# A change to a kernel

A Trainium2 kernel in Tile for eight cores. Each change is traced through the code before it is run; then its result is given, and at the end why.

## The inputs

From the reference program:

~~~python
kernel_name = 'mk_adaln_d2_jaxref_r8_f7acf5'
~~~

The reference program's inputs, by name, type and shape, before any split over the cores:

~~~text
L0_attn_x: bfloat16 [2, 1024, 256]
L0_attn_Wq: bfloat16 [256, 256]
L0_attn_bq: bfloat16 [256]
L0_attn_Wk: bfloat16 [256, 256]
L0_attn_bk: bfloat16 [256]
L0_attn_Wv: bfloat16 [256, 256]
L0_attn_bv: bfloat16 [256]
L0_ffn_gate_w: bfloat16 [64, 256]
L0_ffn_gu_w: bfloat16 [64, 128, 256]
L0_ffn_dp_w: bfloat16 [64, 256, 64]
L0_ffn_sh_gate_w: bfloat16 [64, 256]
L0_ffn_sh_up_w: bfloat16 [64, 256]
L0_ffn_sh_down_w: bfloat16 [256, 64]
L0_ffn_sh_gate1_w: bfloat16 [1, 256]
L0_c: bfloat16 [2, 256]
L0_wmod: bfloat16 [256, 1536]
L1_attn_W_query: bfloat16 [256, 256]
L1_attn_W_key: bfloat16 [256, 256]
L1_attn_W_value: bfloat16 [256, 256]
L1_attn_W_out: bfloat16 [256, 256]
L1_attn_b_out: bfloat16 [256]
L1_ffn_W_q: bfloat16 [256, 128]
L1_ffn_keys: bfloat16 [2, 64, 64]
L1_ffn_down_embed: bfloat16 [512, 256]
L1_ffn_up_embed: bfloat16 [512, 256]
L1_ffn_gate_w: bfloat16 [256, 1024]
L1_ffn_up_w: bfloat16 [256, 1024]
L1_ffn_down_w: bfloat16 [1024, 256]
L1_c: bfloat16 [2, 256]
L1_wmod: bfloat16 [256, 1536]
~~~

## The kernel

This version passes the check below. Parts that the changes do not touch are left out, as marked.

~~~python
import numpy as np
import ml_dtypes
from concourse import mybir
import concourse.bass as bass
F32 = mybir.dt.float32
BF = mybir.dt.bfloat16
FH = mybir.dt.float16
AF = mybir.ActivationFunctionType
ALU = mybir.AluOpType
AX = mybir.AxisListType
ALL = ("core_a", "core_b", "hbm")
GROUPS = [list(range(8))]
# ... lines 13 to 18 left out
def _token_of_slot():
    m = np.arange(128)
    return 2 * (m % 64) + m // 64
def kernel(tc, ins, outs):
    nc = tc.nc
    out = outs[0]
    V, S, G, PE = nc.vector, nc.scalar, nc.gpsimd, nc.tensor
    tok = _token_of_slot()
    diag_neg = np.where(tok[None, :] > tok[:, None], -1e30, 0.0).astype(ml_dtypes.bfloat16)
    diag_negT = np.ascontiguousarray(diag_neg.T)
# ... lines 29 to 34 stand in the diff
    augb_d = nc.inline_tensor(aug_np, name="aug_tab")
    wd = [nc.dram_tensor(f"wd{b}", [8, 1024], FH) for b in range(2)]
# ... lines 37 to 48 stand in the diff
        V.memset(warm[:], 0.0)
        S.activation(warm[:], warm[:], AF.Exp)
        junk = sb.tile([1, 64], FH, name="junk")
        ngate = [0]
        def gate(ap):
            i = ngate[0]
            ngate[0] += 1
            nc.sync.dma_start(out=junk[0:1, i:i + 1], in_=ap)
# ... lines 57 to 60 left out
        xo = sb.tile([128, 2, 256], BF, name="xo")
        xv = ins["L0_attn_x"].rearrange("b (p t) f -> t p b f", t=2)
        nc.sync.dma_start(out=xo[0:64], in_=xv[0])
        nc.scalar.dma_start(out=xo[64:128], in_=xv[1])
        rows = sb.tile([8, 256], BF, name="rows")
        V.memset(rows[:], 0.0)
        identh = sb.tile([128, 128], FH, name="identh")
        nc.scalar.dma_start(out=identh[:], in_=identh_d[:])
        cst = sb.tile([128, 384], BF, name="cst")
        nc.sync.dma_start(out=cst[:], in_=consts_d[:])
        ident, dneg, dnegT = cst[:, 0:128], cst[:, 128:256], cst[:, 256:384]
# ... lines 72 to 106 left out
        late = {}
        def loads_4():
            for i, nm in enumerate(("query", "key", "value")):
                nc.sync.dma_start(out=wqkv[:, :, i, :], in_=ins["L1_attn_W_" + nm].rearrange("(t p) c -> p t c", p=128))
            nc.sync.dma_start(out=w1[:], in_=ins["L1_wmod"].rearrange("(t p) c -> p t c", p=128))
            late["wo"] = kt_load("wo", ins["L1_attn_W_out"], 256)
            late["wqn"] = kt_load("wqn", ins["L1_ffn_W_q"], 128)
            for h in range(2):
                nc.sync.dma_start(out=keys[64 * h:64 * h + 64], in_=ins["L1_ffn_keys"].rearrange("t d k -> d t k"))
            nc.sync.dma_start(out=den[:], in_=ins["L1_ffn_down_embed"].rearrange("(t p) h -> p t h", p=128))
            late["gw1"] = kt_load("gw1", ins["L1_ffn_gate_w"], 1024)
            late["uw1"] = kt_load("uw1", ins["L1_ffn_up_w"], 1024)
# ... lines 119 to 131 stand in the diff
        V.memset(zrow[:], 0.0)
        mhalf = sb.tile([128, 2], F32, name="mhalf")
        V.memset(mhalf[:], -0.5)
        colsp = small(BF)
        for t in range(2):
            PE.transpose(colsp[:, 8 * t:8 * t + 8], rows[0:8, 128 * t:128 * t + 128], ident[0:8, 0:8])
        cols = sb.tile([128, 2, 8], F32, name="cols")
        V.tensor_copy(cols[:].rearrange("p t c -> p (t c)"), colsp[:, 0:16])
        ct = sb.tile([128, 2, 4], F32, name="ct")
        S.activation(ct[:], cols[:, :, 0:4], AF.Tanh, scale=0.5)
        sc = sb.tile([128, 2, 4], F32, name="sc")
        V.scalar_tensor_tensor(out=sc[:], in0=ct[:], scalar=1.0, in1=cols[:, :, 0:4], op0=ALU.add, op1=ALU.mult)
        sch = sb.tile([128, 2, 4], FH, name="sch")
        V.tensor_scalar(out=sch[:], in0=sc[:], scalar1=0.5, scalar2=None, op0=ALU.mult)
# ... lines 146 to 149 left out
        modc = [None, None]
        modg = [sb.tile([128, 2, 2, 256], F32, name=f"modg{L}") for L in range(2)]
        def mod_cols(L, lo, hi, t):
            p = small()
            for blk in range(lo, hi):
                for kt in range(2):
                    PE.matmul(p[:, 2 * blk:2 * blk + 2], wmod[L][:, kt, 128 * blk:128 * blk + 128],
                              sch[:, kt, 2 * L:2 * L + 2], start=(kt == 0), stop=(kt == 1))
            V.tensor_copy(t[:, lo:hi, :].rearrange("p a b -> p (a b)"), p[:, 2 * lo:2 * hi])
            V.tensor_scalar(out=t[:, lo + 2:lo + 4, :], in0=t[:, lo + 2:lo + 4, :], scalar1=1.0, scalar2=None, op0=ALU.add)
        def mod_prep(L, parts=((0, 4), (6, 10))):
            if modc[L] is None:
                modc[L] = sb.tile([128, 12, 2], F32, name=f"modc{L}")
            for lo, hi in parts:
                mod_cols(L, lo, hi, modc[L])
        def mod_gates(L, which=(0, 1)):
            t = modg[L]
            for gi in which:
                p = small()
# ... lines 169 to 172 left out
                a = wk.tile([128, 512], F32, name="mga", tag="f512", bufs=3)
                s = wk.tile([128, 512], F32, name="mgs", tag="f512", bufs=3)
                S.activation(a[:], p[:], AF.Abs)
                V.tensor_scalar(out=s[:], in0=p[:], scalar1=0.0, scalar2=2.0, op0=ALU.is_ge, op1=ALU.mult)
                V.tensor_scalar(out=a[:], in0=a[:], scalar1=0.25, scalar2=None, op0=ALU.max)
                V.scalar_tensor_tensor(out=t[:, gi].rearrange("p b f -> p (b f)"), in0=s[:], scalar=-1.0, in1=a[:],
                                       op0=ALU.add, op1=ALU.mult)
        def layernorm(x_ap, name):
            st = wk.tile([128, 6], F32, name="lnst")
            V.bn_stats(out=st[:], in_=x_ap)
            mv = wk.tile([128, 2], F32, name="lnmv")
            V.bn_aggr(out=mv[:], in_=st[:])
            ve = wk.tile([128, 1], F32, name="lnve")
            V.tensor_scalar(out=ve[:], in0=mv[:, 1:2], scalar1=1e-5, scalar2=None, op0=ALU.add)
            rs = wk.tile([128, 1], F32, name="lnrs")
            G.tensor_tensor(out=rs[:], in0=ve[:], in1=mhalf[:, 0:1], op=ALU.pow)
            n = wk.tile([128, 256], FH, name="lnn")
            V.tensor_scalar(out=n[:], in0=x_ap, scalar1=mv[:, 0:1], scalar2=rs[:], op0=ALU.subtract, op1=ALU.mult)
            return n
        def normT(n, L, which, b, name, natural=False):
            p = small(FH)
            for kt in range(2):
                PE.transpose(p[:, 128 * kt:128 * kt + 128], n[:, 128 * kt:128 * kt + 128], identh[:])
            hT = wk.tile([128, 2, 128], FH, name=name)
            so, co = (0, 2) if which == 0 else (6, 8)
            for kt in range(2):
                o = hT[:, kt, :]
                i = p[:, 128 * kt:128 * kt + 128]
                if natural:
                    o = o.rearrange("p (u t) -> p t u", t=2)
                    i = i.rearrange("p (t u) -> p t u", t=2)
                if kt == 0:
                    S.activation(o, i, AF.Identity, bias=modc[L][:, so + kt, b:b + 1], scale=modc[L][:, co + kt, b:b + 1])
                else:
# ... lines 207 to 217 stand in the diff
        xg = [sb.tile([128, 256], F32, name=f"xg{b}") for b in range(2)]
# ... lines 219 to 234 stand in the diff
                for m in range(2):
                    PE.transpose(p[:, 256 * m + 128 * kt:256 * m + 128 * kt + 128], wkk[:, kt, 128 * m:128 * m + 128], ident)
            V.tensor_copy(wkT[:].rearrange("p a b -> p (a b)"), p[:, 0:512])
        def stage_aq(b):
            hT = wk.tile([128, 2, 128], FH, name="hTa", tag="t16", bufs=8)
            for kt in range(2):
                V.tensor_scalar(out=hT[:, kt, :], in0=hTa[b][:, 128 * kt:128 * kt + 128], scalar1=modc[0][:, 2 + kt, b:b + 1],
                                scalar2=modc[0][:, kt, b:b + 1], op0=ALU.mult, op1=ALU.add)
            q1 = wk.tile([128, 2, 128], FH, name="q1a", tag="t16", bufs=8)
            p = small()
            for m in range(2):
                for kt in range(2):
                    PE.matmul(p[:, 128 * m:128 * m + 128], wq[:, kt, 128 * m:128 * m + 128], hT[:, kt, :],
                              start=(kt == 0), stop=(kt == 1))
            V.tensor_scalar(out=q1[:, 0, :], in0=p[:, 0:128], scalar1=cols[:, 0, 4:5], scalar2=None, op0=ALU.add)
            S.activation(q1[:, 1, :], p[:, 128:256], AF.Identity, bias=cols[:, 1, 4:5])
            q2 = wk.tile([128, 2, 128], FH, name="q2a", tag="t16", bufs=8)
            p = small()
            for m in range(2):
                for kt in range(2):
                    PE.matmul(p[:, 128 * m:128 * m + 128], wkT[:, kt, 128 * m:128 * m + 128], q1[:, kt, :],
                              start=(kt == 0), stop=(kt == 1))
            V.tensor_scalar(out=q2[:, 0, :], in0=p[:, 0:128], scalar1=modc[0][:, 2, b:b + 1], scalar2=None, op0=ALU.mult)
            S.activation(q2[:, 1, :], p[:, 128:256], AF.Identity, scale=modc[0][:, 3, b:b + 1])
            QTs.append(q2)
        def stage_ag(b):
            sab = wk.tile([128, 2, 128], FH, name="sab", tag="t16", bufs=8)
            V.tensor_copy(sab[:], modc[0][:, 0:2, b:b + 1].to_broadcast([128, 2, 128]))
            p = small()
            PE.matmul(p[:, 0:256], ones1[:], bvrow[:, 0:256], start=True, stop=False)
            for kt in range(2):
# ... lines 266 to 290 stand in the diff
                V.tensor_copy(PT[:, 4 * c:4 * c + 4].rearrange("p a b -> p (a b)"), pt[:, 512 * c:512 * c + 512])
            ds = wk.tile([128, 1], F32, name="dsa")
            V.tensor_tensor(out=ds[:], in0=dn[:, 0:1], in1=dn[:, 1:2], op=ALU.add)
            rd = wk.tile([128, 1], F32, name="rda")
            V.reciprocal(out=rd[:], in_=ds[:])
            for m in range(2):
                for k in range(8):
                    PE.matmul(yp[:, 128 * m:128 * m + 128], NN[b][:, k, 128 * m:128 * m + 128], PT[:, k, :], start=(k == 0), stop=(k == 7))
            pn = wk.tile([128, 2, 128], FH, name="pna", tag="t16", bufs=8)
            V.tensor_scalar(out=pn[:, 0, :], in0=yp[:, 0:128], scalar1=modc[0][:, 2, b:b + 1], scalar2=None, op0=ALU.mult)
            S.activation(pn[:, 1, :], yp[:, 128:256], AF.Identity, scale=modc[0][:, 3, b:b + 1])
            y2 = small()
# ... lines 303 to 305 left out
            V.scalar_tensor_tensor(out=t[:], in0=y2[:, 0:256], scalar=rd[:], in1=modg[0][:, 0, b, :], op0=ALU.mult, op1=ALU.mult)
            V.tensor_tensor(out=x1[b][:], in0=t[:], in1=xg[b][:], op=ALU.add)
        gT = sb.tile([128, 2, 4, 2, 2, 64], BF, name="gT")
# ... lines 309 to 314 left out
        def prep_router():
            p = small(BF, 1024)
            for kt in range(2):
                PE.transpose(p[:, 64 * kt:64 * kt + 64], gwn[:, 128 * kt:128 * kt + 128], ident[0:64, 0:64])
            V.tensor_copy(gwT[:].rearrange("p a b -> p (a b)"), p[:, 0:128])
        def prep_experts():
            i = 0
            for kt in range(2):
                for q in range(2):
                    p = small(BF, 1024)
                    for e in range(4):
                        PE.transpose(p[:, 128 * e:128 * e + 128], gun[:, 4 * q + e, 128 * kt:128 * kt + 128], ident)
                    for jj in range(2):
                        o = gT[:, kt, 2 * q + jj].rearrange("p g e i -> p e g i")
                        src = p[:, 256 * jj:256 * jj + 256].rearrange("p (e g i) -> p e g i", e=2, g=2)
                        if i % 2 == 0:
                            V.tensor_copy(o, src)
                        else:
                            S.copy(o, src)
                        i += 1
            dpn2 = sb.tile([128, 2, 512], BF, name="dpn2")
            for t in range(2):
                G.tensor_copy(dpn2[:, t, :].rearrange("p (e i) -> p e i", e=8), dpn[:, :, t, :])
            for t in range(2):
                p = small(BF, 1024)
                for j in range(4):
                    PE.transpose(p[:, 128 * j:128 * j + 128], dpn2[:, t, 128 * j:128 * j + 128], ident)
                if t == 0:
                    V.tensor_copy(dT[:, :, :, t], p[:, 0:512].rearrange("p (j q) -> p j q", j=4))
                else:
                    S.copy(dT[:, :, :, t], p[:, 0:512].rearrange("p (j q) -> p j q", j=4))
            p = small(BF, 1024)
            for kt in range(2):
                PE.transpose(p[:, 128 * kt:128 * kt + 128], shn[:, 128 * kt:128 * kt + 128], ident)
                PE.transpose(p[0:64, 256 + 128 * kt:384 + 128 * kt], shdn[:, kt, :], ident)
# ... lines 350 to 357 stand in the diff
            p = small(BF, 1024)
            wqT = sb.tile([128, 256], BF, name="wqT")
            for kt in range(2):
                PE.transpose(p[:, 128 * kt:128 * kt + 128], late["wqn"][:, kt, :], ident)
            S.copy(wqT[:], p[:, 0:256])
            ph = [small(), small()]
            for kt in range(2):
                for t in range(2):
                    for h in range(2):
                        c0 = 128 * kt + 64 * t
                        PE.matmul(ph[h][:, c0:c0 + 64], wqT[64 * h:64 * h + 64, 128 * kt:128 * kt + 128],
                                  keys[64 * h:64 * h + 64, t, :], start=True, stop=True)
            for h in range(2):
                S.copy(Mk[:].rearrange("p a b c -> p (a b) c")[:, :, 64 * h:64 * h + 64], ph[h][:, 0:256].rearrange("p (a c) -> p a c", c=64))
            for kt in range(2):
                p = small(BF, 1024)
                for q in range(4):
                    PE.transpose(p[:, 128 * q:128 * q + 128], den[:, q, 128 * kt:128 * kt + 128], ident)
                S.copy(deT[:, kt, :], p[:, 0:512])
        Wb = [sb.tile([128, 4, 1024], FH, name=f"Wb{b}") for b in range(2)]
        shp = [sb.tile([64, 128], FH, name=f"shp{b}") for b in range(2)]
        hT2s = []
        def stage_b(b):
# ... lines 381 to 387 stand in the diff
            lg = wk.tile([128, 64], F32, name="lg")
            V.tensor_copy(lg[:], p[:, 0:64])
            m8 = wk.tile([128, 8], F32, name="m8")
            V.max(out=m8[:], in_=lg[:])
            nm = wk.tile([128, 1], F32, name="nmb")
            V.tensor_scalar(out=nm[:], in0=m8[:, 0:1], scalar1=-1.0, scalar2=None, op0=ALU.mult)
            e = wk.tile([128, 64], F32, name="eb")
            S.activation(e[:], lg[:], AF.Exp, bias=nm[:])
            w = wk.tile([128, 64], F32, name="wb_")
            ws = wk.tile([128, 1], F32, name="wsb")
            V.scalar_tensor_tensor(out=w[:], in0=lg[:], scalar=m8[:, 7:8], in1=e[:], op0=ALU.is_ge, op1=ALU.mult, accum_out=ws[:])
            rw = wk.tile([128, 1], F32, name="rwb")
            V.reciprocal(out=rw[:], in_=ws[:])
            wh = wk.tile([128, 64], FH, name="whb")
            V.tensor_scalar(out=wh[:], in0=w[:], scalar1=rw[:], scalar2=None, op0=ALU.mult)
            pw = small(FH)
# ... lines 404 to 411 stand in the diff
        def stage_bs(b):
            hT = hT2s[b]
            p = small()
            for i in range(3):
                for kt in range(2):
                    lhs = g1b[:, kt, :] if i == 2 else shT[:, kt, 64 * i:64 * i + 64]
                    PE.matmul(p[0:64, 128 * i:128 * i + 128], lhs, hT[:, kt, :], start=(kt == 0), stop=(kt == 1))
            sg = wk.tile([64, 128], F32, name="sgb")
            S.activation(sg[:], p[0:64, 256:384], AF.Tanh, scale=0.5)
            sl = wk.tile([64, 128], F32, name="slb")
            S.activation(sl[:], p[0:64, 0:128], AF.Tanh, scale=0.5)
            t1 = wk.tile([64, 128], F32, name="tshb1")
            V.scalar_tensor_tensor(out=t1[:], in0=sl[:], scalar=1.0, in1=p[0:64, 0:128], op0=ALU.add, op1=ALU.mult)
            t = wk.tile([64, 128], F32, name="tshb")
            V.scalar_tensor_tensor(out=t[:], in0=sg[:], scalar=1.0, in1=t1[:], op0=ALU.add, op1=ALU.mult)
            V.scalar_tensor_tensor(out=shp[b][:], in0=p[0:64, 128:256], scalar=0.25, in1=t[:], op0=ALU.mult, op1=ALU.mult)
        part = NN
        RB = NT
        x2 = xg
        def stage_c(b):
# ... lines 432 to 447 stand in the diff
                    dp = small()
                    for r2 in range(2):
                        for j in range(4):
                            PE.matmul(dp[:, 256 * r2:256 * r2 + 256], inter[:, j, 128 * (rr + r2):128 * (rr + r2) + 128],
# ... lines 452 to 458 stand in the diff
            for r in range(8):
                PE.matmul(p[:, 0:256], identh[:], RB[b][:, r, :], start=False, stop=(r == 7))
            t = wk.tile([128, 256], F32, name="t2", tag="tf")
            V.tensor_tensor(out=t[:], in0=p[:, 0:256], in1=modg[0][:, 1, b, :], op=ALU.mult)
            V.tensor_tensor(out=x2[b][:], in0=t[:], in1=x1[b][:], op=ALU.add)
        Qd = [sb.tile([64, 8, 128], FH, name=f"Qd{b}") for b in range(2)]
        Kd = [sb.tile([64, 8, 128], FH, name=f"Kd{b}") for b in range(2)]
# ... lines 466 to 542 stand in the diff
            for kt in range(2):
                PE.transpose(p[:, 128 * kt:128 * kt + 128], cf[:, 128 * kt:128 * kt + 128], identh[:])
            cT = wk.tile([128, 2, 128], FH, name="cTd", tag="t16", bufs=8)
            V.tensor_copy(cT[:].rearrange("p a b -> p (a b)"), p[:, 0:256])
            po = small()
            PE.matmul(po[:, 0:256], ones1[:], bvrow[:, 256:512], start=True, stop=False)
            for kt in range(2):
                PE.matmul(po[:, 0:256], cT[:, kt, :], late["wo"][:, kt, :], start=False, stop=(kt == 1))
            t = wk.tile([128, 256], F32, name="t3", tag="tf")
            V.tensor_tensor(out=t[:], in0=po[:, 0:256], in1=modg[1][:, 0, b, :], op=ALU.mult)
            V.tensor_tensor(out=x3[b][:], in0=t[:], in1=x2[b][:], op=ALU.add)
        H4 = [HT[b][:].rearrange("p a c -> p (a c)").rearrange("p (k c) -> p k c", k=2) for b in range(2)]
        hT4s = []
        ysum = []
        def stage_e1(b):
# ... lines 558 to 564 stand in the diff
        sA = [sb.tile([128, 512], F32, name=f"sA{b}") for b in range(2)]
        def slots(hT, kt):
# ... lines 567 to 585 stand in the diff
            for kt in range(2):
                V.tensor_copy(hs[:, kt, :].rearrange("p (t u) -> p t u", t=2), slots(hT, kt))
                PE.matmul(pa[:], hs[:, kt, :], deT[:, kt, :], start=(kt == 0), stop=(kt == 1))
            th = wk.tile([128, 512], F32, name="the2", tag="thc", bufs=3)
            S.activation(th[:], pa[:], AF.Tanh, scale=0.5)
            V.scalar_tensor_tensor(out=sA[b][:], in0=th[:], scalar=1.0, in1=pa[:], op0=ALU.add, op1=ALU.mult)
        pidv = V.snap(pid) if False else pid
        def stage_e3(b):
            rp = small()
            for t in range(2):
                hsel = wk.tile([128, 2, 64], FH, name="hsel")
                V.tensor_copy(hsel[:], H4[t][:, :, bass.ds(512 * b + 64 * pid, 64)])
# ... lines 598 to 606 left out
            nm = wk.tile([128, 2], F32, name="nme")
            for t in range(2):
                V.max(out=t8[:, t, :], in_=rr[:, t, :])
            V.tensor_scalar(out=nm[:], in0=t8[:, :, 0], scalar1=-1.0, scalar2=None, op0=ALU.mult)
            for t in range(2):
                S.activation(ex[:, t, :], rr[:, t, :], AF.Exp, bias=nm[:, t:t + 1])
                S.activation(e8[:, t, :], t8[:, t, :], AF.Exp, bias=nm[:, t:t + 1])
            cmb = wk.tile([128, 8, 8], F32, name="cmbe")
            V.tensor_tensor(out=cmb[:], in0=e8[:, 0, :].unsqueeze(2).to_broadcast([128, 8, 8]),
                            in1=e8[:, 1, :].unsqueeze(1).to_broadcast([128, 8, 8]), op=ALU.mult)
# ... lines 617 to 619 left out
            V.tensor_reduce(out=Z[:], in_=top[:], op=ALU.add, axis=AX.X)
            rz = wk.tile([128, 1], F32, name="rze")
            z2 = wk.tile([128, 1], F32, name="z2e")
            V.tensor_scalar(out=z2[:], in0=Z[:], scalar1=2.0, scalar2=None, op0=ALU.mult)
            V.reciprocal(out=rz[:], in_=z2[:])
            E = wk.tile([128, 8, 64], F32, name="Ee", tag="f512", bufs=3)
            V.tensor_tensor(out=E[:], in0=ex[:, 0, 0:8].unsqueeze(2).to_broadcast([128, 8, 64]),
                            in1=ex[:, 1, :].unsqueeze(1).to_broadcast([128, 8, 64]), op=ALU.mult)
            Ef = E[:].rearrange("p a b -> p (a b)")
            W = wk.tile([128, 512], F32, name="We", tag="f512", bufs=3)
            sw = wk.tile([128, 1], F32, name="swe")
            V.scalar_tensor_tensor(out=W[:], in0=Ef, scalar=top[:, 7:8], in1=Ef, op0=ALU.is_ge, op1=ALU.mult, accum_out=sw[:])
            dz = wk.tile([128, 1], F32, name="dze")
            V.tensor_tensor(out=dz[:], in0=Z[:], in1=sw[:], op=ALU.subtract)
            V.tensor_tensor(out=W[:, 511:512], in0=W[:, 511:512], in1=dz[:], op=ALU.add)
            a = wk.tile([128, 512], FH, name="ae", tag="slc", bufs=3)
            V.scalar_tensor_tensor(out=a[:], in0=W[:], scalar=rz[:], in1=sA[b][:], op0=ALU.mult, op1=ALU.mult)
            pt = small(FH)
            for q in range(4):
                PE.transpose(pt[:, 128 * q:128 * q + 128], a[:, 128 * q:128 * q + 128], identh[:])
            aT = wk.tile([128, 4, 128], FH, name="aTe")
            S.copy(aT[:].rearrange("p a b -> p (a b)"), pt[:])
            y = small()
            for blk in range(8):
                PE.matmul(y[:, 0:256], mid[b][:, blk, :], dw1[:, blk, :], start=(blk == 0), stop=False)
            for q in range(4):
                PE.matmul(y[:, 0:256], aT[:, q, :], ue[:, q, :], start=False, stop=(q == 3))
            t = wk.tile([128, 256], F32, name="t4", tag="tf")
            V.tensor_tensor(out=t[:], in0=y[:, 0:256], in1=modg[1][:, 1, b, :], op=ALU.mult)
# ... lines 649 to 660 stand in the diff
        gate(NN[1][0:1, 0, 0:1])
        gate(NT[1][0:1, 0, 0:1])
        loads_3()
        stage_a_wk()
        mod_prep(0, ((0, 4),))
        stage_aq(0)
        stage_aq(1)
# ... lines 668 to 679 left out
        gate(HT[1][0:1, 0, 0:1])
# ... lines 681 to 701 left out
~~~

## The check

Each version is built for the chip and then run in the instruction-level simulator with its race detector on. The run must end, and the outputs must be finite and agree with the reference within bounds. A version can fail by a data race, a semaphore race, a deadlock, NaN or inf, wrong values, a read of memory that it has not written, or a refusal by the build. The simulator fills memory that was never written with NaN and refuses most reads of bytes that still belong to an earlier tile. Tile gives a tile its slot at its first write; tiles of one tag take their slots in the order in which the code first writes them, while other ready work may be reordered; a deadlock over slots is found when the kernel is built. The race detector takes semaphore waits and drains, with what follows from them, as order. Queue order serves between TensorE's matmuls and transposes, except in the row-tile case below; on another engine it does not order a compute instruction's write after an earlier compute instruction's read, whatever the distance. It also counts as data races, when nothing orders them, two engines on one PSUM bank and 32-partition quadrant, reads included; two matmuls from different row tiles of one tiling mode into one bank and quadrant; and two Pool instructions in which different Q7 cores both read or both write the same 16 partitions, the cores being counted from each operand's start partition. A wait on an engine's compute instruction covers its earlier compute instructions. Most reads of SBUF or PSUM bytes last written under another tensor's name are refused, padding included.

## Change 1, to the kernel above

~~~diff
--- before.py
+++ after.py
@@ -29,6 +29,10 @@
     ident_np = np.eye(128).astype(ml_dtypes.bfloat16)
     consts = np.concatenate([ident_np, diag_neg, diag_negT], axis=1)
     consts_d = nc.inline_tensor(consts, name="consts_tab")
+    mw_np = np.zeros((128, 15 * 128), ml_dtypes.bfloat16)
+    mw_np[:, 896:1024] = diag_neg
+    mw_np[:, 1024:] = -1e30
+    mw_d = nc.inline_tensor(mw_np, name="mask_tab")
     identh_d = nc.inline_tensor(np.eye(128).astype(np.float16), name="identh_tab")
     aug_np = np.zeros((128, 1), np.float32)
     aug_np[[80, 112], 0] = 1.0
@@ -37,12 +41,10 @@
     with (
         tc.sbuf_pool(name="sb", bufs=1) as sb,
         tc.sbuf_pool(name="wk", bufs=2) as wk,
-        tc.psum_pool(name="psb", bufs=2) as psb,
-        tc.psum_pool(name="pss", bufs=4) as pss,
+        tc.psum_pool(name="pss", bufs=7) as pss,
+        tc.psum_pool(name="psa", bufs=1) as psa,
         tc.manual_schedule(engines={mybir.EngineType.SP}),
     ):
-        def big(dt=F32, n=1024):
-            return psb.tile([128, n], dt, name="big", tag="big")
         def small(dt=F32, n=512):
             return pss.tile([128, n], dt, name="small", tag="small")
         warm = sb.tile([128, 2], F32, name="warm")
@@ -119,13 +121,10 @@
             nc.sync.dma_start(out=dw1[:], in_=ins["L1_ffn_down_w"].rearrange("(t p) h -> p t h", p=128))
             nc.sync.dma_start(out=ue[:], in_=ins["L1_ffn_up_embed"].rearrange("(t p) h -> p t h", p=128))
         pid = V.partition_id()
+        pid_sp = nc.sync.partition_id()
         HT = [sb.tile([128, 8, 256], FH, name=f"HT{b}") for b in range(2)]
-        mw = HT[1][:].rearrange("p a c -> p (a c)").bitcast(BF)[:, 0:1920]
-        G.memset(mw[:, 0:896], 0.0)
-        G.memset(mw[:, 1024:1920], -1e30)
-        V.tensor_copy(mw[:, 896:1024], dneg)
         mask0 = sb.tile([128, 1024], BF, name="mask0")
-        V.tensor_copy(mask0[:], mw[:, bass.ds((7 - pid) * 128, 1024)])
+        nc.sync.dma_start(out=mask0[:], in_=mw_d[:, bass.ds((7 - pid_sp) * 128, 1024)])
         ones1 = sb.tile([1, 128], BF, name="ones1")
         V.memset(ones1[:], 1.0)
         zrow = sb.tile([1, 512], BF, name="zrow")
@@ -207,11 +206,14 @@
                     V.tensor_scalar(out=o, in0=i, scalar1=modc[L][:, co + kt, b:b + 1],
                                     scalar2=modc[L][:, so + kt, b:b + 1], op0=ALU.mult, op1=ALU.add)
             return hT
+        def coll(stream, dsts):
+            return tc.collective(replica_groups=GROUPS, shared_outs=list(dsts), sems=len(dsts), stream=stream)
+        def send(cc, i, dst, src, **kw):
+            inc = cc.remote_dma_broadcast_einops(dst, src, remote_sem=cc.sems[i], **kw)
+            cc.wait_inc(cc.sems[i], inc, acquire=[dst])
         def bcast(dst, src, stream, **kw):
-            with tc.collective(replica_groups=GROUPS, shared_outs=[dst], sems=1, stream=stream) as cc:
-                (r,) = cc.sems
-                inc = cc.remote_dma_broadcast_einops(dst, src, remote_sem=r, **kw)
-                cc.wait_inc(r, inc, acquire=[dst])
+            with coll(stream, [dst]) as cc:
+                send(cc, 0, dst, src, **kw)
         NN = [sb.tile([128, 8, 256], FH, name=f"NN{b}") for b in range(2)]
         NT = [sb.tile([128, 8, 256], FH, name=f"NT{b}") for b in range(2)]
         x1 = [sb.tile([128, 256], F32, name=f"x1{b}") for b in range(2)]
@@ -219,16 +221,23 @@
         wkT = sb.tile([128, 2, 256], BF, name="wkT")
         QTs = []
         hTa = []
-        def stage_a1(b):
-            n = layernorm(xo[:, b, :], f"n{b}")
-            bcast(NN[b][:], n[:], f"s{b}", repeat="R p f -> S p R f")
-            p = small(FH)
-            for kt in range(2):
-                PE.transpose(p[:, 128 * kt:128 * kt + 128], n[:, 128 * kt:128 * kt + 128], identh[:])
-            nT = wk.tile([128, 256], FH, name="nTa", tag="t16", bufs=8)
-            V.tensor_copy(nT[:], p[:, 0:256])
-            bcast(NT[b][:], nT[:], f"s{b}", repeat="R p f -> S p R f")
-            hTa.append(nT)
+        def stage_a1():
+            with coll("a", [NN[0][:], NT[0][:], NN[1][:], NT[1][:]]) as cc:
+                ns = []
+                with tc.high_priority():
+                    for b in range(2):
+                        ns.append(layernorm(xo[:, b, :], f"n{b}"))
+                for b in range(2):
+                    n = ns[b]
+                    with tc.high_priority():
+                        p = small(FH)
+                        for kt in range(2):
+                            PE.transpose(p[:, 128 * kt:128 * kt + 128], n[:, 128 * kt:128 * kt + 128], identh[:])
+                        nT = wk.tile([128, 256], FH, name="nTa", tag="t16", bufs=8)
+                        V.tensor_copy(nT[:], p[:, 0:256])
+                    send(cc, 2 * b + 1, NT[b][:], nT[:], repeat="R p f -> S p R f")
+                    send(cc, 2 * b, NN[b][:], n[:], repeat="R p f -> S p R f")
+                    hTa.append(nT)
         def stage_a_wk():
             p = small(BF, 1024)
             for kt in range(2):
@@ -266,25 +275,25 @@
                 PE.matmul(p[:, 0:256], sab[:, kt, :], wv[:, kt, :], start=False, stop=(kt == 1))
             t = wk.tile([128, 256], F32, name="tga", tag="tf")
             V.tensor_tensor(out=t[:], in0=p[:, 0:256], in1=modg[0][:, 0, b, :], op=ALU.mult)
-            G.tensor_tensor(out=xg[b][:], in0=t[:], in1=xo[:, b, :], op=ALU.add)
+            V.tensor_tensor(out=xg[b][:], in0=t[:], in1=xo[:, b, :], op=ALU.add)
         def stage_a2(b):
-            sp = big()
+            sp = [small(), small()]
             for c in range(2):
-                PE.matmul(sp[:, 512 * c:512 * c + 512], ident, mask0[:, 512 * c:512 * c + 512], start=True, stop=False)
+                PE.matmul(sp[c][:], ident, mask0[:, 512 * c:512 * c + 512], start=True, stop=False)
                 for kt in range(2):
-                    PE.matmul(sp[:, 512 * c:512 * c + 512], QTs[b][:, kt, :],
+                    PE.matmul(sp[c][:], QTs[b][:, kt, :],
                               NT[b][:, 4 * c:4 * c + 4, 128 * kt:128 * kt + 128], start=False, stop=(kt == 1))
-            mx = wk.tile([128, 1], F32, name="mxa")
-            V.tensor_reduce(out=mx[:], in_=sp[:], op=ALU.max, axis=AX.X)
+            mx = wk.tile([128, 512], F32, name="mxa", tag="f512", bufs=3)
+            V.tensor_tensor_scan(out=mx[:], data0=sp[0][:], data1=sp[1][:], initial=-3e38, op0=ALU.max, op1=ALU.max)
             nm = wk.tile([128, 1], F32, name="nma")
-            V.tensor_scalar(out=nm[:], in0=mx[:], scalar1=-1.0 / 16, scalar2=None, op0=ALU.mult)
+            V.tensor_scalar(out=nm[:], in0=mx[:, 511:512], scalar1=-1.0 / 16, scalar2=None, op0=ALU.mult)
             P = wk.tile([128, 1024], FH, name="Pa", tag="p16", bufs=6)
             dn = wk.tile([128, 2], F32, name="dna")
             PT = wk.tile([128, 8, 128], FH, name="PTa", tag="p16", bufs=6)
-            pt = big(FH)
+            pt = small(FH, 1024)
             yp = small()
             for c in range(2):
-                S.activation(P[:, 512 * c:512 * c + 512], sp[:, 512 * c:512 * c + 512], AF.Exp, bias=nm[:], scale=1.0 / 16,
+                S.activation(P[:, 512 * c:512 * c + 512], sp[c][:], AF.Exp, bias=nm[:], scale=1.0 / 16,
                              accum_out=dn[:, c:c + 1])
                 for k in range(4 * c, 4 * c + 4):
                     PE.transpose(pt[:, 128 * k:128 * k + 128], P[:, 128 * k:128 * k + 128], identh[:])
@@ -350,8 +359,8 @@
             V.tensor_copy(shT[:].rearrange("p a b -> p (a b)"), p[:, 0:256])
             V.tensor_copy(shdT[:], p[0:64, 256:512])
         wqk = sb.tile([128, 2, 8, 2, 2, 32], BF, name="wqk")
+        V.memset(wqk[:], 0.0)
         def prep_l1():
-            G.memset(wqk[:], 0.0)
             for kt in range(2):
                 for i in range(2):
                     G.tensor_copy(wqk[:, kt, :, i, :, 0:16], wqkv[:, kt, i, :].rearrange("p (s h d) -> p s h d", s=8, h=2))
@@ -381,7 +390,10 @@
             n = layernorm(x1[b][:], "n2")
             hT = normT(n, 0, 1, b, "hTb")
             hT2s.append(hT)
-            bcast(HT[b][:], hT[:].rearrange("p a c -> p (a c)"), f"s{b}", repeat="R p f -> S p R f")
+            wdst = wd[b][:, :].rearrange("e (r f) -> e r f", r=8)
+            cx = coll(f"b{b}", [HT[b][:], wdst])
+            cc = cx.__enter__()
+            send(cc, 0, HT[b][:], hT[:].rearrange("p a c -> p (a c)"), repeat="R p f -> S p R f")
             p = small()
             for kt in range(2):
                 PE.matmul(p[:, 0:64], hT[:, kt, :], gwT[:, kt, :], start=(kt == 0), stop=(kt == 1))
@@ -404,8 +416,8 @@
             PE.transpose(pw[0:64, 0:128], wh[:], identh[:])
             wT = wk.tile([64, 128], FH, name="wTb")
             V.tensor_copy(wT[:], pw[0:64, 0:128])
-            wdst = wd[b][:, :].rearrange("e (r f) -> e r f", r=8)
-            bcast(wdst, wT[:], f"s{b}", rearrange="R (S e) f -> S e R f")
+            send(cc, 1, wdst, wT[:], rearrange="R (S e) f -> S e R f")
+            cx.__exit__(None, None, None)
             wsrc = wd[b][:, :].rearrange("(j e) f -> e j f", e=2)
             for e2 in range(2):
                 nc.sync.dma_start(out=Wb[b][64 * e2:64 * e2 + 64], in_=wsrc[e2].partition_broadcast(64))
@@ -432,16 +444,16 @@
             for c in range(2):
                 inter = wk.tile([128, 4, 512], FH, name="inter")
                 for j in range(4):
-                    gu = big()
+                    gu = [small(), small()]
                     for g in range(2):
                         for kt in range(2):
-                            PE.matmul(gu[:, 512 * g:512 * g + 512], gT[:, kt, j, g].rearrange("p e i -> p (e i)"),
+                            PE.matmul(gu[g][:], gT[:, kt, j, g].rearrange("p e i -> p (e i)"),
                                       HT[b][:, 4 * c:4 * c + 4, 128 * kt:128 * kt + 128], start=(kt == 0), stop=(kt == 1))
                     th = wk.tile([128, 512], F32, name="thc", bufs=3)
-                    S.activation(th[:], gu[:, 0:512], AF.Tanh, scale=0.5)
+                    S.activation(th[:], gu[0][:], AF.Tanh, scale=0.5)
                     sl = wk.tile([128, 512], FH, name="slc", bufs=3)
-                    V.scalar_tensor_tensor(out=sl[:], in0=th[:], scalar=1.0, in1=gu[:, 0:512], op0=ALU.add, op1=ALU.mult)
-                    V.scalar_tensor_tensor(out=inter[:, j, :], in0=gu[:, 512:1024], scalar=0.5, in1=sl[:], op0=ALU.mult, op1=ALU.mult)
+                    V.scalar_tensor_tensor(out=sl[:], in0=th[:], scalar=1.0, in1=gu[0][:], op0=ALU.add, op1=ALU.mult)
+                    V.scalar_tensor_tensor(out=inter[:, j, :], in0=gu[1][:], scalar=0.5, in1=sl[:], op0=ALU.mult, op1=ALU.mult)
                     (G if j % 2 else V).tensor_tensor(out=inter[:, j, :], in0=inter[:, j, :],
                                                       in1=Wb[b][:, j, 512 * c:512 * c + 512], op=ALU.mult)
                 for rr in range(0, 4, 2):
@@ -452,7 +464,7 @@
                                       dT[:, j].rearrange("p q t -> p (q t)"), start=(j == 0), stop=(j == 3))
                     r = 4 * c + rr
                     S.copy(part[b][:, r:r + 2, :].rearrange("p a b -> p (a b)"), dp[:])
-            bcast(RB[b][:], part[b][:], f"s{b}", rearrange="R p S f -> S p R f")
+            bcast(RB[b][:], part[b][:], f"c{b}", rearrange="R p S f -> S p R f")
         def stage_c2(b):
             p = small()
             PE.matmul(p[:, 0:256], shp[b][:], shdT[:], start=True, stop=False)
@@ -466,77 +478,104 @@
         Vd = [sb.tile([128, 8, 34], FH, name=f"Vd{b}") for b in range(2)]
         vsrc = [sb.tile([128, 8, 2, 17], FH, name=f"vsrc{b}") for b in range(2)]
         for b in range(2):
-            G.memset(vsrc[b][:], 1.0)
+            V.memset(vsrc[b][:], 1.0)
         Cd = [sb.tile([128, 8, 32], FH, name=f"Cd{b}") for b in range(2)]
         x3 = [sb.tile([128, 256], F32, name=f"x3{b}") for b in range(2)]
         def stage_d1(b):
             n = layernorm(x2[b][:], "n3")
             hT = normT(n, 1, 0, b, "hTd")
             qk = wk.tile([128, 8, 128], FH, name="qkd", tag="p16", bufs=6)
-            p = big()
-            for s in range(8):
-                for kt in range(2):
-                    PE.matmul(p[:, 128 * s:128 * s + 128], wqk[:, kt, s].rearrange("p i h d -> p (i h d)"), hT[:, kt, :], start=(kt == 0), stop=(kt == 1))
-            V.tensor_scalar(out=qk[:, 0:4].rearrange("p a b -> p (a b)"), in0=p[:, 0:512], scalar1=augb[:, 0:1], scalar2=None, op0=ALU.add)
-            S.activation(qk[:, 4:8].rearrange("p a b -> p (a b)"), p[:, 512:1024], AF.Identity, bias=augb[:, 0:1])
+            for c in range(2):
+                p = small()
+                for s in range(4):
+                    for kt in range(2):
+                        PE.matmul(p[:, 128 * s:128 * s + 128], wqk[:, kt, 4 * c + s].rearrange("p i h d -> p (i h d)"), hT[:, kt, :], start=(kt == 0), stop=(kt == 1))
+                o = qk[:, 4 * c:4 * c + 4].rearrange("p a b -> p (a b)")
+                if c == 0:
+                    V.tensor_scalar(out=o, in0=p[:], scalar1=augb[:, 0:1], scalar2=None, op0=ALU.add)
+                else:
+                    S.activation(o, p[:], AF.Identity, bias=augb[:, 0:1])
             pv = small()
             for kt in range(2):
                 PE.matmul(pv[:, 0:256], hT[:, kt, :], wqkv[:, kt, 2, :], start=(kt == 0), stop=(kt == 1))
             V.tensor_copy(vsrc[b][:, :, :, 0:16], pv[:, 0:256].rearrange("p (s h d) -> p s h d", s=8, h=2))
-            bcast(Qd[b][:], qk[0:64], f"s{b}", rearrange="R p S f -> S p R f")
-            bcast(Kd[b][:], qk[64:128], f"s{b}", rearrange="R p S f -> S p R f")
-            bcast(Vd[b][:], vsrc[b][:].rearrange("p s h d -> p s (h d)"), f"s{b}", rearrange="R p S f -> S p R f")
+            with coll(f"d{b}", [Qd[b][:], Kd[b][:], Vd[b][:]]) as cc:
+                send(cc, 0, Qd[b][:], qk[0:64], rearrange="R p S f -> S p R f")
+                send(cc, 1, Kd[b][:], qk[64:128], rearrange="R p S f -> S p R f")
+                send(cc, 2, Vd[b][:], vsrc[b][:].rearrange("p s h d -> p s (h d)"), rearrange="R p S f -> S p R f")
         augb = sb.tile([128, 1], F32, name="augb")
         nc.scalar.dma_start(out=augb[:], in_=augb_d[:])
-        nmx = [sb.tile([128, 2, 32], FH, name=f"nmx{i}") for i in range(3)]
+        nmx = [sb.tile([128, 8, 2, 32], FH, name=f"nmx{b}") for b in range(2)]
         for t in nmx:
-            G.memset(t[:], 0.0)
+            V.memset(t[:], 0.0)
         def stage_d2(b):
-            cp = small()
+            cp = psa.tile([128, 512], F32, name="acc", tag="acc")
             PE.matmul(cp[:, 0:272], zrow[:, 0:128], zrow[:, 0:272], start=True, stop=False)
-            for qb in range(8):
-                nk = qb + 1
-                pm = wk.tile([128, 2, 2], F32, name="pmd", bufs=3)
-                nch = (nk + 3) // 4
-                for ch in range(nch):
-                    kbs = range(4 * ch, min(nk, 4 * ch + 4))
-                    w = 128 * len(kbs)
+            qa = wk.tile([64, 8, 128], FH, name="qad", bufs=2)
+            Kf = [Kd[b][32 * h:32 * h + 17].rearrange("p a c -> p (a c)") for h in range(2)]
+            def row_max(qbs):
+                for qb in qbs:
+                    nk = qb + 1
+                    w = 64 * nk
+                    jk = wk.tile([128, 2, 512], F32, name="jkd", bufs=2)
+                    lhs = [Qd[b][32 * h:32 * h + 17, qb, :] for h in range(2)]
+                    if nk <= 4:
+                        sps = [[small()] for h in range(2)]
+                        for h in range(2):
+                            PE.matmul(sps[h][0][:, 0:2 * w], lhs[h], Kf[h][:, 0:2 * w], start=True, stop=False)
+                        for h in range(2):
+                            PE.matmul(sps[h][0][:, 2 * w - 128:2 * w], ident, dneg, start=False, stop=True)
+                        pair = [(sps[h][0][:, 0:w], sps[h][0][:, w:2 * w]) for h in range(2)]
+                    else:
+                        sps = [[small(), small()] for h in range(2)]
+                        for i in range(2):
+                            for h in range(2):
+                                PE.matmul(sps[h][i][:, 0:w], lhs[h], Kf[h][:, i * w:i * w + w], start=True, stop=(i == 0))
+                        for h in range(2):
+                            PE.matmul(sps[h][1][:, w - 128:w], ident, dneg, start=False, stop=True)
+                        pair = [(sps[h][0][:, 0:w], sps[h][1][:, 0:w]) for h in range(2)]
                     for h in range(2):
-                        rl = slice(32 * h, 32 * h + 17)
-                        sp = small()
-                        diag = kbs[-1] == qb
-                        PE.matmul(sp[:, 0:w], Qd[b][rl, qb, :], Kd[b][rl, kbs[0]:kbs[-1] + 1, :], start=True, stop=not diag)
-                        if diag:
-                            PE.matmul(sp[:, w - 128:w], ident, dneg, start=False, stop=True)
-                        V.tensor_reduce(out=pm[:, h, ch:ch + 1], in_=sp[:, 0:w], op=ALU.max, axis=AX.X)
-                nx = nmx[qb % 3]
-                if nch == 2:
-                    V.scalar_tensor_tensor(out=nx[:, :, 16], in0=pm[:, :, 0], scalar=1.0, in1=pm[:, :, 1], op0=ALU.mult, op1=ALU.max)
-                    V.tensor_scalar(out=nx[:, :, 16], in0=nx[:, :, 16], scalar1=-1.0, scalar2=None, op0=ALU.mult)
-                else:
-                    V.tensor_scalar(out=nx[:, :, 16], in0=pm[:, :, 0], scalar1=-1.0, scalar2=None, op0=ALU.mult)
+                        V.tensor_tensor_scan(out=jk[:, h, 0:w], data0=pair[h][0], data1=pair[h][1], initial=-3e38, op0=ALU.max, op1=ALU.max)
+                    V.tensor_scalar(out=nmx[b][:, qb, :, 16], in0=jk[:, :, w - 1], scalar1=-1.0, scalar2=None, op0=ALU.mult)
                 mr = small()
-                PE.matmul(mr[0:64, 0:128], nx[:].rearrange("p h c -> p (h c)"), identh[:], start=True, stop=True)
-                qa = wk.tile([64, 128], FH, name="qad", bufs=3)
-                V.tensor_tensor(out=qa[:], in0=mr[0:64, 0:128], in1=Qd[b][:, qb, :], op=ALU.add)
-                for h in range(2):
-                    rl = slice(32 * h, 32 * h + 17)
-                    st = big()
-                    for kb in range(nk):
-                        PE.matmul(st[:, 128 * kb:128 * kb + 128], Kd[b][rl, kb, :], qa[rl, :], start=True, stop=(kb < qb))
-                    PE.matmul(st[:, 128 * qb:128 * qb + 128], ident, dnegT, start=False, stop=True)
-                    P = wk.tile([128, 1024], FH, name="Pd", tag="p16", bufs=6)
-                    S.activation(P[:, 0:128 * nk], st[:, 0:128 * nk], AF.Exp, scale=0.25)
-                    for kb in range(nk):
-                        c0 = 34 * qb + 17 * h
-                        PE.matmul(cp[:, c0:c0 + 17], P[:, 128 * kb:128 * kb + 128],
-                                  Vd[b][:, kb, 17 * h:17 * h + 17], start=False, stop=(qb == 7 and kb == 7 and h == 1))
+                for i, qb in enumerate(qbs):
+                    PE.matmul(mr[0:64, 128 * i:128 * i + 128], nmx[b][:, qb].rearrange("p h c -> p (h c)"), identh[:], start=True, stop=True)
+                V.tensor_tensor(out=qa[:, qbs[0]:qbs[-1] + 1], in0=mr[0:64, 0:128 * len(qbs)].rearrange("p (a c) -> p a c", c=128),
+                                in1=Qd[b][:, qbs[0]:qbs[-1] + 1, :], op=ALU.add)
+            def exp_pv(qbs):
+                for qb in qbs:
+                    nk = qb + 1
+                    P = [wk.tile([128, 1024], FH, name="Pd", tag="p16", bufs=6) for h in range(2)]
+                    for k0 in range(0, nk, 4):
+                        kbs = range(k0, min(nk, k0 + 4))
+                        st = [small(), small()]
+                        for kb in kbs:
+                            for h in range(2):
+                                PE.matmul(st[h][:, 128 * (kb - k0):128 * (kb - k0) + 128], Kf[h][:, 128 * kb:128 * kb + 128],
+                                          qa[32 * h:32 * h + 17, qb, :], start=True, stop=(kb < qb))
+                        if kbs[-1] == qb:
+                            for h in range(2):
+                                PE.matmul(st[h][:, 128 * (qb - k0):128 * (qb - k0) + 128], ident, dnegT, start=False, stop=True)
+                        for h in range(2):
+                            S.activation(P[h][:, 128 * k0:128 * (kbs[-1] + 1)], st[h][:, 0:128 * len(kbs)], AF.Exp, scale=0.25)
+                    for h in range(2):
+                        for kb in range(nk):
+                            c0 = 34 * qb + 17 * h
+                            PE.matmul(cp[:, c0:c0 + 17], P[h][:, 128 * kb:128 * kb + 128],
+                                      Vd[b][:, kb, 17 * h:17 * h + 17], start=False, stop=(qb == 7 and kb == 7 and h == 1))
+            groups = [(0, 1, 2, 3), (4, 5), (6, 7)]
+            row_max(groups[0])
+            row_max(groups[1])
+            exp_pv(groups[0])
+            row_max(groups[2])
+            exp_pv(groups[1])
+            exp_pv(groups[2])
             cv = cp[:, 0:272].rearrange("p (q h d) -> p q h d", q=8, h=2)
             rc = wk.tile([128, 8, 2], F32, name="rcd")
             V.reciprocal(out=rc[:], in_=cv[:, :, :, 16])
             ctx = wk.tile([128, 8, 2, 16], FH, name="ctxd")
             V.tensor_tensor(out=ctx[:], in0=cv[:, :, :, 0:16], in1=rc[:].unsqueeze(3).to_broadcast([128, 8, 2, 16]), op=ALU.mult)
-            bcast(Cd[b][:], ctx[:].rearrange("p q h d -> p q (h d)"), f"s{b}", rearrange="R p S f -> S p R f")
+            bcast(Cd[b][:], ctx[:].rearrange("p q h d -> p q (h d)"), f"e{b}", rearrange="R p S f -> S p R f")
         def stage_d3(b):
             p = small(FH)
             cf = Cd[b][:].rearrange("p r f -> p (r f)")
@@ -558,7 +597,7 @@
             n = layernorm(x3[b][:], "n4")
             hT = normT(n, 1, 1, b, f"hTe{b}", natural=True)
             hT4s.append(hT)
-            bcast(H4[b], hT[:], f"s{b}", repeat="R p k c -> S p k (R c)")
+            bcast(H4[b], hT[:], f"f{b}", repeat="R p k c -> S p k (R c)")
         def hperm(ap):
             return ap
         mid = [sb.tile([128, 8, 128], FH, name=f"mid{b}") for b in range(2)]
@@ -567,19 +606,20 @@
             return hT[:, kt, :].rearrange("p (u t) -> p t u", t=2)
         def stage_e2(b):
             hT = hT4s[b]
-            g, u = big(), big()
-            for wt, dst in ((late["gw1"], g), (late["uw1"], u)):
-                for blk in range(8):
-                    for kt in range(2):
-                        PE.matmul(dst[:, 128 * blk:128 * blk + 128], wt[:, kt, 128 * blk:128 * blk + 128],
-                                  slots(hT, kt), start=(kt == 0), stop=(kt == 1))
             sl = wk.tile([128, 1024], FH, name="sle", tag="p16", bufs=6)
             for c in range(2):
+                g, u = small(), small()
+                for wt, dst in ((late["gw1"], g), (late["uw1"], u)):
+                    for blk in range(4):
+                        bs = 512 * c + 128 * blk
+                        for kt in range(2):
+                            PE.matmul(dst[:, 128 * blk:128 * blk + 128], wt[:, kt, bs:bs + 128],
+                                      slots(hT, kt), start=(kt == 0), stop=(kt == 1))
                 cs = slice(512 * c, 512 * c + 512)
                 th = wk.tile([128, 512], F32, name="the", tag="thc", bufs=3)
-                S.activation(th[:], g[:, cs], AF.Tanh, scale=0.5)
-                V.scalar_tensor_tensor(out=sl[:, cs], in0=th[:], scalar=1.0, in1=g[:, cs], op0=ALU.add, op1=ALU.mult)
-                V.scalar_tensor_tensor(out=mid[b][:, 4 * c:4 * c + 4].rearrange("p a c -> p (a c)"), in0=u[:, cs], scalar=0.5,
+                S.activation(th[:], g[:], AF.Tanh, scale=0.5)
+                V.scalar_tensor_tensor(out=sl[:, cs], in0=th[:], scalar=1.0, in1=g[:], op0=ALU.add, op1=ALU.mult)
+                V.scalar_tensor_tensor(out=mid[b][:, 4 * c:4 * c + 4].rearrange("p a c -> p (a c)"), in0=u[:], scalar=0.5,
                                        in1=sl[:, cs], op0=ALU.mult, op1=ALU.mult)
             pa = small()
             hs = wk.tile([128, 2, 128], FH, name="hse", tag="t16", bufs=8)
@@ -649,12 +689,11 @@
             xb = wk.tile([128, 256], BF, name="xbe")
             V.tensor_tensor(out=xb[:], in0=t[:], in1=x3[b][:], op=ALU.add)
             OB = NT[b][:].bitcast(BF)
-            bcast(OB, xb[:], f"s{b}", repeat="R p f -> S p R f")
+            bcast(OB, xb[:], f"g{b}", repeat="R p f -> S p R f")
             ov = out[b].rearrange("(r u t) f -> t u r f", t=2, u=64)
             nc.sync.dma_start(out=ov[0], in_=OB[0:64])
             nc.scalar.dma_start(out=ov[1], in_=OB[64:128])
-        stage_a1(0)
-        stage_a1(1)
+        stage_a1()
         gate(NN[0][0:1, 0, 0:1])
         gate(NT[0][0:1, 0, 0:1])
         loads_2()
~~~

### Trace

1. The diff, hunk by hunk.
 - `mw_d`: DRAM table [128, 1920] BF.
 - Pools: `psb` goes, `pss` has 7 slots, `psa` 1.
 - `mask0`: loaded by a SP DMA at an offset from `pid_sp`; the build of `mw` inside `HT[1]` goes.
 - `coll`/`send`: one collective may hold several destinations, one semaphore each.
 - `stage_a1`: both batches in one stream "a", sends `NT` then `NN`.
 - `stage_ag`: the `xg` add moves to Vector.
 - `stage_a2`: two one-bank tiles, and `tensor_tensor_scan` for the row max.
 - `wqk`, `vsrc`, `nmx` memsets move to Vector; `wqk`'s moves out of `prep_l1`.
 - `stage_b`: collective held open over two sends; new stream names b to g.
 - `stage_c`, `stage_d1`, `stage_e2`: `big` becomes pairs of `small`.
 - `stage_d2`: rewritten as `row_max` and `exp_pv`, with `jkd`, a wider `qad`, per-batch `nmx`, and `acc`.

2. PSUM space. A `small` tile is 512 fp32 or 1024 two-byte elements, 2 KiB, one bank. Seven plus one `acc` is 8 banks, the whole of PSUM. `pt = small(FH, 1024)` is 2048 bytes. It fits exactly.

3. Mask. `mw_np` has zeros in 0:896, `diag_neg` in 896:1024, -1e30 in 1024:1920. For pid 0 the slice is 896:1920, for pid 3 it is 512:1536, for pid 7 it is 0:1024. These match the removed memsets and copy. The register belongs to SP and the DMA is on SP, issued ahead of the gates printed below, so `mask0` does not wait behind them. `HT[1]` loses its early write; its printed gate is far below, and `stage_b` sends into `HT[b]` with `acquire=[dst]`. Whether any left-out line reads `mw` is not shown.

4. `stage_a1`. Does the pair of layernorms exhaust `lnn`, which has 2 slots? Batch 0 takes one, batch 1 the other; both are read by transposes and sends, with no third demand inside the block. `nTa` takes two of eight `t16` slots. Semaphore indices are 1, 0, 3, 2, in agreement with the list `NN0, NT0, NN1, NT1`. Each destination has its own semaphore, so no increment can meet another's wait.

5. `stage_b`. Enter, send 0 into `HT[b]`, router work, send 1 into `wdst`, exit. Can cores wait on each other in a cycle? Every core sends 0 before anything that depends on 1, and its source `hT` does not depend on any destination of this collective. The wait for `wd[b]` precedes the SP loads of `Wb`, and `acquire=[dst]` names the buffer. Streams are now separate per stage; `RB` = `NT` and `part` = `NN` are reused, and each is listed in its own collective's `shared_outs`, which is what announces that a destination is free. The builder's inside is not printed, but the lines give no missing name.

6. `stage_a2` accumulation. `sp[0]`: mask matmul start=True, then kt 0, kt 1 with stop. `sp[1]` the same, in its own bank. The stage's tiles are sp0, sp1, pt, yp, y2: five of seven. The Exp reads `sp[c][:]` after `nm`. No open group shares a bank.

7. Scan operands. `data0=sp[0][:], data1=sp[1][:]` are both PSUM, and so are both entries of `pair[h]`. Is this allowed? The Trainium skill, in the PSUM page, says a VectorE instruction may take only one tensor input from PSUM, and that with two the second reads as zeros with no error. So it is not described as a refusal. Semantics with honest reads: state = max(max(d0, state), d1), so the last column holds the max over both halves. With zeros it is max(max of half one, 0). Does either value change the output? The value is only subtracted from every score of a row, `bias=nm` in a2 and the extra row 16 of `qa` in d2, and the sum divides by the same factor (`dn`, or column 16 of `Vd`). A softmax is unchanged by that shift unless Exp overflows or everything underflows. In a2 half one always holds unmasked block 0 with pid 0 masking only its diagonal part; scores there are scaled by 1/16. In d2 fp16 overflow needs a scaled gap above about 11. With layer-normalised inputs neither is indicated. The open risk is a builder check on two PSUM inputs.

8. `row_max`, qb 0: nk=1, w=64; one bank per head, columns 0:128, diagonal at 0:128, pair 0:64 and 64:128; result `jk[:, :, 63]`. qb 3: w=256, columns 0:512, diagonal 384:512. qb 4: w=320, keys 0:320 and 320:640 in two banks, diagonal at 192:320 of the second, which is keys 512:640. qb 7: w=512, diagonal 384:512 of the second bank, keys 896:1024. All exact. `jk` is read at w-1, which the scan wrote.

9. Row tiles. Head 0 starts at partition 0, head 1 at 32, K=17. Are two row tiles in one bank? `sps[0]` and `sps[1]` are separate tiles, as are `st[0]` and `st[1]`, so each bank takes one head; the identity matmul uses all 128 rows, another tiling mode, in queue order. On slot reuse the next writer waits for the scan or Exp that read the former tile.

10. `nmx` and `qa`. `V.memset(t[:], 0.0)` covers all 512 elements; column 16 is then overwritten. The matmul gives 64 rows; group (0,1,2,3) fills 512 columns of `mr`, groups of two fill 256. Each start clears bits only, and the columns are disjoint. `qa` is written for 0:4, 4:6, 6:8 before each `exp_pv` group reads it.

11. `exp_pv`. qb 5: k0=0 has kb 0..3 all complete; k0=4 has kb 4, 5, then `dnegT` at columns 128:256 with start=False. The last start in that bank was kb 5's, whose bits are set, so the mask adds. P is written 0:768 and read as blocks 0..5. `acc` starts with the zero matmul over 0:272 and every later matmul uses start=False in its own bank; no other tile shares it. Batch 1's `acc` waits for batch 0's `ctx`, which is earlier work.

12. Slot deadlock. In qb 4 four banks are first written in order sps[0][0], sps[1][0], sps[0][1], sps[1][1]; qb 5 needs four with three free, and the fourth comes after qb 4's scan, which waits on nothing later. `exp_pv` takes pairs released by Exp. `p16` needs two of six per qb. `gu`, `g`, `u` pairs are freed by their own readers. No cycle forms.

13. Remaining. `stage_d1` c=0 uses s 0..3, c=1 uses 4..7, output blocks agree. `stage_e2` bs = 512c + 128blk covers 0..1023. `wqk` is zeroed on Vector before Pool copies into it, tracked by Tile. SBUF growth is about 8 KiB for `jkd`, 3.25 for `qad` and 1.6 for `nmx`; the total cannot be formed from printed lines.

14. Weighing. Indices, banks, groups and slots close. The riskiest access is the scan with two PSUM inputs: step 7 closes its numerical effect through the subtract-and-normalise lines, while a build refusal stays possible. A pass is the likelier forecast, with refusal next.

Verdict before the run: it passes the check (chance of passing: 66 in 100).

### Result

The version was refused by the build.

~~~text
AssertionError: tensor_tensor_scan: data0 and data1 cannot both be in PSUM
~~~

## Trying a fix

Step 7 found it: the message's `data0` and `data1` are `sp[0][:]` and `sp[1][:]` in `stage_a2`, both PSUM. The scan over `pair[h]` in `row_max` repeats the slip. Each scan needs one input in SBUF; its own fp32 output tile can hold that copy.

~~~diff
--- before.py
+++ after.py
@@ -285,5 +285,6 @@
                               NT[b][:, 4 * c:4 * c + 4, 128 * kt:128 * kt + 128], start=False, stop=(kt == 1))
             mx = wk.tile([128, 512], F32, name="mxa", tag="f512", bufs=3)
-            V.tensor_tensor_scan(out=mx[:], data0=sp[0][:], data1=sp[1][:], initial=-3e38, op0=ALU.max, op1=ALU.max)
+            S.copy(mx[:], sp[1][:])
+            V.tensor_tensor_scan(out=mx[:], data0=sp[0][:], data1=mx[:], initial=-3e38, op0=ALU.max, op1=ALU.max)
             nm = wk.tile([128, 1], F32, name="nma")
             V.tensor_scalar(out=nm[:], in0=mx[:, 511:512], scalar1=-1.0 / 16, scalar2=None, op0=ALU.mult)
@@ -536,5 +537,6 @@
                         pair = [(sps[h][0][:, 0:w], sps[h][1][:, 0:w]) for h in range(2)]
                     for h in range(2):
-                        V.tensor_tensor_scan(out=jk[:, h, 0:w], data0=pair[h][0], data1=pair[h][1], initial=-3e38, op0=ALU.max, op1=ALU.max)
+                        S.copy(jk[:, h, 0:w], pair[h][1])
+                        V.tensor_tensor_scan(out=jk[:, h, 0:w], data0=pair[h][0], data1=jk[:, h, 0:w], initial=-3e38, op0=ALU.max, op1=ALU.max)
                     V.tensor_scalar(out=nmx[b][:, qb, :, 16], in0=jk[:, :, w - 1], scalar1=-1.0, scalar2=None, op0=ALU.mult)
                 mr = small()
~~~

Each scan now has one PSUM input and one fp32 SBUF input, so the assertion holds at both places and the maximum covers both halves. No tile is added, so space and slot counts stay. The scan reads and writes the same columns of `mx` or `jk`, a risk if in-place use is refused. A second fault in the new collectives, or an SBUF total that left-out lines hide, could still show; a pass remains likelier. Chance of passing: 70 in 100.

The patched version was refused by the build.

~~~text
ValueError: Not enough space for pool "wk" with 72.8125 kb per partition, max_allocated=0 in MemoryType.SB. There was 61.90625 kb per partition left
Pool allocated at kernel.py:43
~~~

### A second try, on top of the first

The assertion no longer shows; the build now stops at space, a fault likely hidden by it, since the first patch added no tile. Pool `wk` wants 72.8125 kb and 61.90625 are left: 10.90625 too much. Change 1 brought in `jkd` (4 KiB, two slots: 8), widened `qad` to 2 KiB in two slots (4, formerly 0.75) and made `nmx` two 1 KiB tiles in `sb` (2, formerly 0.375). Moving `jkd`, one head at a time, into the 2 KiB slots of tag `f512` frees 8; `qad` with one slot frees 2; one `nmx` for both batches leaves 1 more for `wk`. A repair needs 10.90625 and this gives 11. `acc` already has a single slot, so the batches meet there anyway.

~~~diff
--- before.py
+++ after.py
@@ -507,5 +507,5 @@
         augb = sb.tile([128, 1], F32, name="augb")
         nc.scalar.dma_start(out=augb[:], in_=augb_d[:])
-        nmx = [sb.tile([128, 8, 2, 32], FH, name=f"nmx{b}") for b in range(2)]
+        nmx = [sb.tile([128, 8, 2, 32], FH, name="nmx")]
         for t in nmx:
             V.memset(t[:], 0.0)
@@ -513,5 +513,5 @@
             cp = psa.tile([128, 512], F32, name="acc", tag="acc")
             PE.matmul(cp[:, 0:272], zrow[:, 0:128], zrow[:, 0:272], start=True, stop=False)
-            qa = wk.tile([64, 8, 128], FH, name="qad", bufs=2)
+            qa = wk.tile([64, 8, 128], FH, name="qad", bufs=1)
             Kf = [Kd[b][32 * h:32 * h + 17].rearrange("p a c -> p (a c)") for h in range(2)]
             def row_max(qbs):
@@ -519,5 +519,4 @@
                     nk = qb + 1
                     w = 64 * nk
-                    jk = wk.tile([128, 2, 512], F32, name="jkd", bufs=2)
                     lhs = [Qd[b][32 * h:32 * h + 17, qb, :] for h in range(2)]
                     if nk <= 4:
@@ -537,10 +536,11 @@
                         pair = [(sps[h][0][:, 0:w], sps[h][1][:, 0:w]) for h in range(2)]
                     for h in range(2):
-                        S.copy(jk[:, h, 0:w], pair[h][1])
-                        V.tensor_tensor_scan(out=jk[:, h, 0:w], data0=pair[h][0], data1=jk[:, h, 0:w], initial=-3e38, op0=ALU.max, op1=ALU.max)
-                    V.tensor_scalar(out=nmx[b][:, qb, :, 16], in0=jk[:, :, w - 1], scalar1=-1.0, scalar2=None, op0=ALU.mult)
+                        jk = wk.tile([128, 512], F32, name="jkd", tag="f512", bufs=3)
+                        S.copy(jk[:, 0:w], pair[h][1])
+                        V.tensor_tensor_scan(out=jk[:, 0:w], data0=pair[h][0], data1=jk[:, 0:w], initial=-3e38, op0=ALU.max, op1=ALU.max)
+                        V.tensor_scalar(out=nmx[0][:, qb, h, 16:17], in0=jk[:, w - 1:w], scalar1=-1.0, scalar2=None, op0=ALU.mult)
                 mr = small()
                 for i, qb in enumerate(qbs):
-                    PE.matmul(mr[0:64, 128 * i:128 * i + 128], nmx[b][:, qb].rearrange("p h c -> p (h c)"), identh[:], start=True, stop=True)
+                    PE.matmul(mr[0:64, 128 * i:128 * i + 128], nmx[0][:, qb].rearrange("p h c -> p (h c)"), identh[:], start=True, stop=True)
                 V.tensor_tensor(out=qa[:, qbs[0]:qbs[-1] + 1], in0=mr[0:64, 0:128 * len(qbs)].rearrange("p (a c) -> p a c", c=128),
                                 in1=Qd[b][:, qbs[0]:qbs[-1] + 1, :], op=ALU.add)
~~~

`wk` falls to 62.8125 kb and the space left rises to 62.90625, so it fits by 0.09375. Each `jkd` is read only where written and is released by its own negation; batch 1's `qad` waits only for batch 0's earlier work, so no slot cycle forms. Tile orders the reuse of `nmx` columns after the `mr` matmuls. The margin is thin, and the simulator has not yet run: races or collective faults may still show. Chance of passing: 66 in 100.

The patched version passed the check.

The run confirms that both scans are accepted and that pool `wk` fits; the patched version was not run on a chip. The patch cures both faults and keeps the scans and their full range. It adds a ScalarE copy before each scan, and gives up `qad`'s second slot and the per-batch `nmx`, so batch 1's `row_max` can overlap less with batch 0. No hunk was tested alone, and the `wk` margin is thin.

## Why change 1 failed

The deciding rule is the builder's: a `tensor_tensor_scan` may take at most one of its two inputs from PSUM. The Trainium skill's PSUM page states the same limit for the hardware: one PSUM tensor input per VectorE instruction, a second being read as zeros. Before the change each maximum was a `tensor_reduce` with a single PSUM input, and the partial maxima were combined from `pm` in SBUF.

The second rule is that a pool has to hold the sum over its tags of slots times the largest tile, in what the pools before it leave. Tiles in `sb` therefore count against `wk` too. Before the change the row maxima needed only the few columns of `pm` and `mx`, where each scan writes a running maximum for every column.

The trace in hindsight. Step 7 reached the first fault and then let it go. It recalled the one-input limit and concluded "So it is not described as a refusal". An input that the hardware reads as zeros leaves the scan without its second half, and the step itself named a builder check as open. It then asked whether zeros would change a softmax, which is moot when no program is built. Step 14 repeated this with "closes its numerical effect". The pool in `small` and the one-input limit were enough to forecast a failure. The numerical argument was also loose: the claim that no overflow is "indicated" rested on no printed bound.

The second fault was touched by step 13. Its growth figures for `jkd`, `qad` and `nmx` are right, and the total indeed cannot be formed from printed lines, but step 14 did not weigh that growth as a risk. The run for the first try showed that it was decisive. `mx`, now [128, 512] F32, rightly adds nothing, because tag `f512` already has slots of this size; the patched version puts `jkd` there too.

Step 3 holds: 7 times 128 is 896, and the ranges of `mw_np` hold what the removed memsets and copy wrote. Step 9 gives each head its own bank correctly. Step 5 is wrong about `part`: the collective of `stage_c` lists only `RB[b][:]` in `shared_outs`, while `part[b]`, which is `NN[b]`, is its source and is written locally by `S.copy`. That had no part in either refusal.

To carry over. When a change replaces a one-input reduction of a matmul result by a two-input VectorE instruction, look up the pool of each tensor input: by the skill page the second of two from PSUM is read as zeros, and for `tensor_tensor_scan` the build refuses the pair, however harmless the numerical effect of the misread would be. Then count what its full-width output adds to SBUF, slots included; a growth of several KiB per partition with an unknown total is a risk to weigh in the forecast.
